# A change to a kernel

A Trainium2 kernel in Tile for eight cores. Each change is traced through the code before it is run; then its result is given, and at the end why.

## The inputs

From the reference program:

~~~python
kernel_name = 'mk_xattn_seq_d1_seqx_r4_fa4a87'
_drawn_inputs = setup_float32
def setup_float32(seed: int=0):
    np.random.seed(seed)
    _w = jnp.asarray
    def _rec_inputs():
        import jax
        import jax.numpy as jnp
        _rk = jax.random.key(0)
        x = -0.000125 + 0.9999 * jax.random.normal(jax.random.fold_in(_rk, 1), (16, 128, 1024), jnp.float32)
        _lenS = 128 - jax.random.randint(jax.random.fold_in(_rk, 7), (16,), 0, max(1, 128 // 4) + 1, jnp.int32)
        _lenS2 = 128 - jax.random.randint(jax.random.fold_in(_rk, 8), (16,), 0, max(1, 128 // 4) + 1, jnp.int32)
        _ctx_4096P = jax.random.normal(jax.random.fold_in(_rk, 11), (16, 16, 1024), jnp.float32)
        _ctx_4096c = jax.random.dirichlet(jax.random.fold_in(_rk, 511), 0.3 * jnp.ones((16,), jnp.float32), (16, 128))
        _ctx_4096t = jnp.einsum('bsk,bkd->bsd', _ctx_4096c, _ctx_4096P)
        _ctx_4096t = _ctx_4096t * jax.lax.rsqrt(jnp.mean(jnp.square(_ctx_4096t)) + 1e-12) * 0.953939
        ctx_4096 = -1.52775e-05 + 0.999936 * (_ctx_4096t + 0.3 * jax.random.normal(jax.random.fold_in(_rk, 611), (16, 128, 1024), jnp.float32))
        return (x, ctx_4096)
    x, ctx_4096 = _rec_inputs()
    def _L0_xattn_setup():
        import jax, jax.numpy as jnp
        import numpy as np
        B, C, N, H = (16, 128, 1024, 8)
        key = jax.random.key(0)
        ks = jax.random.split(key, 10)
        s = 0.02
        return {'rgb_emb': jax.random.normal(ks[0], (B, C, N), jnp.float32), 'geo_emb': jax.random.normal(ks[1], (B, C, N), jnp.float32), 'wq_rgb': jax.random.normal(ks[2], (C, C), jnp.float32) * s, 'wk_rgb': jax.random.normal(ks[3], (C, C), jnp.float32) * s, 'wv_rgb': jax.random.normal(ks[4], (C, C), jnp.float32) * s, 'wq_point': jax.random.normal(ks[5], (C, C), jnp.float32) * s, 'wk_point': jax.random.normal(ks[6], (C, C), jnp.float32) * s, 'wv_point': jax.random.normal(ks[7], (C, C), jnp.float32) * s, 'proj_r2p': jax.random.normal(ks[8], (C, C), jnp.float32) * s, 'proj_p2r': jax.random.normal(ks[9], (C, C), jnp.float32) * s}
    _L0_xattn_all = _L0_xattn_setup()
    _L0_xattn_in = {k: v for k, v in _L0_xattn_all.items() if k in ('wq_rgb', 'wk_rgb', 'wv_rgb', 'wq_point', 'wk_point', 'wv_point', 'proj_r2p', 'proj_p2r')}
    del _L0_xattn_all
    return {'x': x, 'ctx_4096': ctx_4096, 'L0_xattn_wq_rgb': _L0_xattn_in['wq_rgb'], 'L0_xattn_wk_rgb': _L0_xattn_in['wk_rgb'], 'L0_xattn_wv_rgb': _L0_xattn_in['wv_rgb'], 'L0_xattn_wq_point': _L0_xattn_in['wq_point'], 'L0_xattn_wk_point': _L0_xattn_in['wk_point'], 'L0_xattn_wv_point': _L0_xattn_in['wv_point'], 'L0_xattn_proj_r2p': _L0_xattn_in['proj_r2p'], 'L0_xattn_proj_p2r': _L0_xattn_in['proj_p2r']}
def setup_float32(seed=0):
    import zlib
    import numpy as np
    out = dict(_drawn_inputs(seed))
    spreads = {}
    factors = {'L0_xattn_wq_rgb': 8.0,
     'L0_xattn_wk_rgb': 8.0,
     'L0_xattn_wv_rgb': 5.733,
     'L0_xattn_wq_point': 8.0,
     'L0_xattn_wk_point': 8.0,
     'L0_xattn_wv_point': 6.041,
     'L0_xattn_proj_r2p': 5.559,
     'L0_xattn_proj_p2r': 5.836}
    for name, (base, spread) in spreads.items():
        noise = np.random.default_rng([zlib.crc32(name.encode()), seed]).standard_normal(out[name].shape)
        drawn = base * np.exp(spread * noise) if base else spread * noise
        out[name] = jnp.asarray(drawn.astype(out[name].dtype))
    for name, factor in factors.items():
        out[name] = (out[name] * factor).astype(out[name].dtype)
    return out
def setup_inputs():
    return {k: jnp.asarray(v).astype(jnp.bfloat16) for k, v in setup_float32(0).items()}
~~~

## The kernel

This version passes the check below.

~~~python
import itertools
import concourse.bass as bass
import concourse.tile as tile
from concourse import mybir
from concourse.libnrt import PhysicalAddress, TRN2_NUM_CORES_PER_NODE
from concourse.replica_groups import get_dma_mask_from_physical, logical_to_physical_core_id
BF = mybir.dt.bfloat16
F32 = mybir.dt.float32
ACTF = mybir.ActivationFunctionType
ALU = mybir.AluOpType
AX = mybir.AxisListType
ENG = mybir.EngineType
C, N, D = 128, 1024, 16
NB = 2
HALF = 512
BIG = -(2.0 ** 100)
def input_shard_spec():
    return {
        "x": (("core_a", "core_b", "hbm"), None, None),
        "ctx_4096": (("core_a", "core_b", "hbm"), None, None),
    }
def kernel(tc, ins, outs):
    nc = tc.nc
    x, g, out = ins["x"], ins["ctx_4096"], outs[0]
    W = {k[len("L0_xattn_"):]: v for k, v in ins.items() if k.startswith("L0_xattn_")}
    sl = [slice(0, HALF), slice(HALF, N)]
    quads = [slice(32 * q, 32 * q + 32) for q in range(4)]
    with (
        tc.sbuf_pool(name="const", bufs=1) as cp,
        tc.sbuf_pool(name="data", bufs=1) as dp,
        tc.psum_pool(name="bank", bufs=1) as pp,
    ):
        recv = [[dp.tile([C, N], BF, name=f"recv{r}_{b}") for b in range(NB)] for r in range(1, 8)]
        flat_recv = [t for row in recv for t in row]
        xs = [dp.tile([C, N], BF, name=f"x{b}") for b in range(NB)]
        gs = [dp.tile([C, N], BF, name=f"g{b}") for b in range(NB)]
        ot = [[dp.tile([C, HALF], BF, name=f"o{b}_{h}") for h in range(2)] for b in range(NB)]
        wt = {k: cp.tile([C, C], BF, name=f"n_{k}") for k in
              ("wq_rgb", "wk_rgb", "wk_point", "wq_point", "proj_p2r", "proj_r2p", "wv_point", "wv_rgb")}
        ident = cp.tile([C, C], BF, name="ident")
        mask = cp.tile([C, 2 * D], BF, name="mask")
        mfull = cp.tile([C, C], BF, name="mfull")
        junk = cp.tile([C, HALF], BF, name="junk")
        QK = [cp.tile([C, C], BF, name=f"QK{i}") for i in range(2)]
        KQ = cp.tile([C, 2, C], BF, name="KQ")
        PT = cp.tile([C, 2, C], BF, name="PT")
        sums = ((0, 0), (0, 1), (1, 0))
        xg = {bh: cp.tile([C, HALF], BF, name=f"xg{bh[0]}{bh[1]}") for bh in sums}
        VT = cp.tile([C, 2, C], BF, name="VT")
        groups = [
            [(1, 0, 0)], [(2, 0, 0)], [(1, 0, 1)], [(4, 0, 0)], [(5, 0, 0), (6, 0, 0)], [(3, 0, 0), (4, 0, 1)],
            [(5, 0, 1), (7, 0, 0), (2, 0, 1)], [(3, 0, 1)], [(6, 0, 1)], [(7, 0, 1)],
            [(1, 1, 0)], [(2, 1, 0), (4, 1, 0), (1, 1, 1)], [(5, 1, 0), (6, 1, 0), (3, 1, 0)],
            [(4, 1, 1), (5, 1, 1), (7, 1, 0)], [(2, 1, 1), (3, 1, 1)], [(6, 1, 1)], [(7, 1, 1)],
        ]
        sem_of = {p: i for i, gr in enumerate(groups) for p in gr}
        uid = itertools.count()
        def bank(i, shape, dt=F32):
            return pp.tile(shape, dt, name=f"bank{next(uid)}", offset=i * 2048)
        def dcopy(dst, src):
            nc.vector.tensor_copy(dst, src)
        def acopy(dst, src):
            nc.scalar.copy(dst, src)
        class Batch:
            def __init__(self, b):
                self.b = b
                t = lambda shape, nm, dt=BF: dp.tile(shape, dt, name=f"{nm}_{b}")
                self.xT = [t([C, 4, C], f"xT{h}") for h in range(2)]
                self.gT = ([t([C, 4, C], f"gT{h}") for h in range(2)] if b else
                           [t([C, 4, 4, 32], f"gT{h}") for h in range(2)])
                self.M = t([C, C], "M")
                self.T = [t([C, C], f"T{i}") for i in range(2)]
                self.nm = [t([C, 1], f"nm{i}", F32) for i in range(2)]
                self.ssum = [t([C, 1], f"ss{i}", F32) for i in range(2)]
                self.rs = [t([C, 1], f"rs{i}", F32) for i in range(2)]
                self.A = [t([C, 2 * D], f"A{i}") for i in range(2)]
                self.At = [t([C, 2 * D], f"At{i}") for i in range(2)]
                self.B = [t([C, C], f"B{i}") for i in range(2)]
                self.V = [[t([C, HALF], f"V{i}{h}") for h in range(2)] for i in range(2)]
                self.po, self.po_bank, self.pc, self.addend = {}, {}, {}, {}
            def tr(self, which, lo, n, bk):
                src = (xs, gs)[which][self.b]
                p = bank(bk, [C, n, C], BF)
                for k in range(n):
                    nc.tensor.transpose(p[:, k, :], src[:, (lo + k) * C:(lo + k + 1) * C], ident[:])
                return p
            def tr_rows(self, which, lo, rows, bks, pre=0):
                src = (xs, gs)[which][self.b]
                nt = C // rows // len(bks)
                ps = [bank(bk, [C, nt, 2 * HALF], BF) for bk in bks]
                for k in range(-pre, 4):
                    for r in range(C // rows):
                        rs = slice(rows * r, rows * r + rows)
                        d, t = ((512, junk[rs, 0:C]) if k < 0 else
                                (k * rows, src[rs, (lo + k) * C:(lo + k + 1) * C]))
                        nc.tensor.transpose(ps[r // nt][:, r % nt, d:d + rows], t, ident[rs, rs])
                return [p[:, :, 0:4 * rows].rearrange("p r (k q) -> p k r q", q=rows) for p in ps]
            def mm_M(self, pms, lo, n):
                for p, cs in zip(pms, (slice(0, 80), slice(80, C))):
                    for k in range(lo, lo + n):
                        nc.tensor.matmul(p[:], lhsT=self.xT[k // 4][:, k % 4, :], rhs=self.gT[k // 4][:, k % 4, cs],
                                         start=(k == 0), stop=(k == 7))
            def mm_M2(self, pms, lo, n):
                for p, qs in zip(pms, (slice(0, 3), slice(3, 4))):
                    for k in range(lo, lo + n):
                        nc.tensor.matmul(p[:], lhsT=self.xT[k // 4][:, k % 4, :], rhs=self.gT[k // 4][:, qs, k % 4, :],
                                         start=(k == 0), stop=(k == 7))
            def mm_T(self, i, bk):
                p = bank(bk, [C, C])
                nc.tensor.matmul(p[:], lhsT=self.M[:], rhs=QK[i][:], start=True, stop=True)
                return p
            def mm_mask(self, bk):
                p = bank(bk, [C, 2 * D])
                nc.tensor.matmul(p[:], lhsT=ident[:], rhs=mask[:], start=True, stop=False)
                return p
            def mm_S(self, i, p, masked=True):
                for q in quads:
                    if not masked:
                        nc.tensor.matmul(p[q, :], lhsT=ident[:, q], rhs=mask[:], start=True, stop=False)
                    l, r = (self.T[0][:, q], KQ[:, 0, q]) if i == 0 else (KQ[:, 1, q], self.T[1][:, q])
                    nc.tensor.matmul(p[q, :], lhsT=l, rhs=r, start=False, stop=True)
            def rmax(self, i, p):
                nc.vector.tensor_reduce(out=self.nm[i][:], in_=p[:], axis=AX.X, op=ALU.max, negate=True)
            def exp(self, i, p):
                nc.scalar.activation(out=self.A[i][:], in_=p[:], func=ACTF.Exp, bias=self.nm[i][:],
                                     accum_out=self.ssum[i][:])
            def tA(self, i):
                nc.vector.transpose(self.At[i][:], self.A[i][:])
            def recip(self, i):
                nc.vector.reciprocal(self.rs[i][:], self.ssum[i][:])
            def mm_B(self, i, bk):
                p = bank(bk, [C, C])
                for q in quads:
                    nc.tensor.matmul(p[q, :], lhsT=self.At[i][q, :], rhs=PT[q, i, :], start=True, stop=True)
                return p
            def evB(self, i, p):
                if i == 0:
                    nc.vector.tensor_scalar_mul(self.B[0][:], p[:], self.rs[0][:])
                else:
                    nc.scalar.activation(out=self.B[1][:], in_=p[:], func=ACTF.Copy, scale=self.rs[1][:])
            def mm_V(self, i, h, bk, part=None, into=None):
                r_ = (part if isinstance(part, slice) else
                      slice(0, HALF) if part is None else slice(part * 256, part * 256 + 256))
                s_ = slice(h * HALF + r_.start, h * HALF + r_.stop)
                p = bank(bk, [C, s_.stop - s_.start]) if into is None else into
                dst = p[:] if into is None else p[:, r_]
                nc.tensor.matmul(dst, lhsT=VT[:, i, :], rhs=(gs, xs)[i][self.b][:, s_], start=True, stop=True)
                return p
            def evV(self, eng, i, h, p, part=None):
                s_ = (part if isinstance(part, slice) else
                      slice(0, HALF) if part is None else slice(part * 256, part * 256 + 256))
                eng(self.V[i][h][:, s_], p[:, s_] if p.shape[-1] == HALF else p[:])
            def piece(self, name, h, c0, c1, bk):
                self.pc[name] = (h, slice(c0, c1))
                self.po_bank[name] = bk
            def resid(self, name, bare_x=False):
                h, cs = self.pc[name]
                w = cs.stop - cs.start
                full = slice(h * HALF + cs.start, h * HALF + cs.stop)
                self.po[name] = bank(self.po_bank[name], [C, w])
                if (self.b, h) in sums:
                    srcs = (xg[self.b, h][:, cs],)
                elif bare_x:
                    srcs, self.addend[name] = (gs[self.b][:, full],), xs[self.b][:, full]
                else:
                    srcs = (xs[self.b][:, full], gs[self.b][:, full])
                for i, src in enumerate(srcs):
                    nc.tensor.matmul(self.po[name][:], lhsT=ident[:], rhs=src, start=(i == 0), stop=False)
            def mm_out(self, names, order=(0, 1)):
                for i in order:
                    for name in names:
                        h, cs = self.pc[name]
                        first = name not in self.po
                        if first:
                            self.po[name] = bank(self.po_bank[name], [C, cs.stop - cs.start])
                            self.addend[name] = xg[self.b, h][:, cs]
                        nc.tensor.matmul(self.po[name][:], lhsT=self.B[i][:], rhs=self.V[i][h][:, cs],
                                         start=first, stop=(i == order[1]))
            def ev_out(self, eng, name):
                h, cs = self.pc[name]
                if name in self.addend:
                    nc.vector.tensor_tensor(out=ot[self.b][h][:, cs], in0=self.po[name][:], in1=self.addend[name],
                                            op=ALU.add)
                else:
                    eng(ot[self.b][h][:, cs], self.po[name][:])
        def wtr(names, bk):
            p = bank(bk, [C, len(names), C], BF)
            for i, k in enumerate(names):
                nc.tensor.transpose(p[:, i, :], wt[k][:], ident[:])
            return p
        def fill(n, cols=256):
            for _ in range(n):
                nc.tensor.matmul(pj[:, 0:cols], lhsT=junk[:, 0:C], rhs=junk[:, 0:cols], start=True, stop=True)
        with tc.manual_schedule(engines={ENG.PE, ENG.DVE, ENG.Activation, ENG.SP, ENG.Pool}):
            nc.sync.dma_start(out=xs[0][:, sl[0]], in_=x[0, :, sl[0]])
            nc.sync.dma_start(out=gs[0][:, sl[0]], in_=g[0, :, sl[0]])
            nc.sync.dma_start(out=xs[0][:, sl[1]], in_=x[0, :, sl[1]])
            nc.sync.dma_start(out=gs[0][:, sl[1]], in_=g[0, :, sl[1]])
            for k in ("wq_rgb", "wk_rgb", "wk_point", "wq_point", "proj_p2r"):
                nc.sync.dma_start(out=wt[k][:], in_=W[k][:, :])
            nc.sync.dma_start(out=xs[1][:], in_=x[1, :, :])
            nc.sync.dma_start(out=gs[1][:], in_=g[1, :, :])
            nc.scalar.preload_act_table(ACTF.Exp)
            nc.vector.memset(junk[:], 0.0)
            nc.vector.memset(ident[:], 0.0)
            nc.vector.memset(mfull[:], 0.0)
            nc.gpsimd.affine_select(out=ident[:], in_=ident[:], compare_op=ALU.not_equal, fill=1.0, base=0,
                                    pattern=[[-1, C]], channel_multiplier=1)
            m4 = mfull[:].rearrange("p (a b) -> p a b", b=D)
            nc.gpsimd.affine_select(out=m4, in_=m4, compare_op=ALU.is_ge, fill=BIG, base=0,
                                    pattern=[[-D, 8], [0, D]], channel_multiplier=1)
            nc.gpsimd.affine_select(out=m4, in_=m4, compare_op=ALU.is_ge, fill=BIG, base=D - 1,
                                    pattern=[[D, 8], [0, D]], channel_multiplier=-1)
            for k in ("wv_rgb", "wv_point", "proj_r2p"):
                nc.gpsimd.dma_start(out=wt[k][:], in_=W[k][:, :])
            def add_residuals(b, h):
                nc.gpsimd.tensor_tensor(out=xg[b, h][:], in0=xs[b][:, sl[h]], in1=gs[b][:, sl[h]], op=ALU.add)
            add_residuals(0, 0)
            add_residuals(0, 1)
            with tc.collective(replica_groups=[list(range(8))], shared_outs=[t[:] for t in flat_recv], sems=len(groups)) as cc:
                add_residuals(1, 0)
                pj = bank(6, [C, HALF])
                fill(3, 512)
                fill(1, 384)
                for q in quads:
                    nc.vector.tensor_copy(mask[q, :], mfull[q, q])
                a = Batch(0)
                for p in ((0, 0, 0, 114, 0), (1, 0, 114, 396, 3), (5, 0, 396, 512, 1), (2, 1, 0, 288, 7), (3, 1, 288, 416, 4), (4, 1, 416, 512, 6)):
                    a.piece(*p)
                def rows_of(t, n):
                    return t.rearrange("p k (r q) -> p k r q", r=n)
                (p,) = a.tr_rows(0, 0, 64, (0,))
                dcopy(rows_of(a.xT[0][:], 2), p)
                p, p_ = a.tr_rows(1, 0, 64, (2, 3), 3)
                dcopy(a.gT[0][:, 0:2], p[:, :, 0].rearrange("p k (n q) -> p n k q", q=32))
                acopy(a.gT[0][:, 2:4], p_[:, :, 0].rearrange("p k (n q) -> p n k q", q=32))
                (p,) = a.tr_rows(0, 4, 64, (4,), 3)
                dcopy(rows_of(a.xT[1][:], 2), p)
                p, p_ = a.tr_rows(1, 4, 32, (0, 6), 3)
                acopy(a.gT[1][:, 0:2], p.rearrange("p k r q -> p r k q"))
                dcopy(a.gT[1][:, 2:4], p_.rearrange("p k r q -> p r k q"))
                pms = [bank(2, [C, 96]), bank(4, [C, 32])]
                pqk0 = wtr(("wq_rgb",), 3)
                dcopy(QK[0][:], pqk0[:, 0, :])
                a.mm_M2(pms, 0, 4)
                a.mm_M2(pms, 4, 4)
                dcopy(a.M[:, 0:96], pms[0][:])
                acopy(a.M[:, 96:C], pms[1][:])
                pqk1 = wtr(("wk_rgb",), 0)
                dcopy(QK[1][:], pqk1[:, 0, :])
                pv1 = wtr(("wv_rgb",), 5)
                acopy(VT[:, 1, :], pv1[:, 0, :])
                pv0 = wtr(("wv_point",), 1)
                dcopy(VT[:, 0, :], pv0[:, 0, :])
                pkq = wtr(("wk_point", "wq_point"), 6)
                nc.vector.tensor_scalar_mul(KQ[:, 0], pkq[:, 0, :], 0.25)
                s0 = a.mm_mask(7)
                ppt = bank(3, [C, 2, C], BF)
                nc.tensor.transpose(ppt[:, 1, :], wt["proj_r2p"][:], ident[:])
                t0 = [bank(2, [C, 80]), bank(4, [C, 48])]
                for p, cs in zip(t0, (slice(0, 80), slice(80, C))):
                    nc.tensor.matmul(p[:], lhsT=a.M[:], rhs=QK[0][:, cs], start=True, stop=True)
                nc.tensor.transpose(ppt[:, 0, :], wt["proj_p2r"][:], ident[:])
                t1 = a.mm_T(1, 0)
                va, vb = slice(0, 384), slice(384, HALF)
                v10a = a.mm_V(1, 0, 5, va)
                acopy(a.T[0][:, 0:80], t0[0][:])
                dcopy(a.T[0][:, 80:C], t0[1][:])
                acopy(a.T[1][:], t1[:])
                nc.vector.tensor_scalar_mul(KQ[:, 1], pkq[:, 1, :], 0.25)
                dcopy(PT[:], ppt[:])
                a.mm_S(0, s0)
                s1 = bank(2, [C, 2 * D])
                a.mm_S(1, s1, False)
                a.evV(acopy, 1, 0, v10a, va)
                a.rmax(0, s0)
                a.rmax(1, s1)
                v10b = a.mm_V(1, 0, 4, vb)
                a.evV(dcopy, 1, 0, v10b, vb)
                v00 = a.mm_V(0, 0, 1)
                v11 = a.mm_V(1, 1, 6)
                v01 = bank(5, [C, HALF])
                a.mm_V(0, 1, 5, 0, v01)
                a.exp(0, s0)
                a.exp(1, s1)
                a.tA(0)
                a.recip(0)
                a.tA(1)
                a.recip(1)
                b0 = a.mm_B(0, 7)
                b1 = a.mm_B(1, 2)
                a.mm_V(0, 1, 5, 1, v01)
                a.resid(1)
                a.resid(3)
                a.evV(acopy, 0, 0, v00)
                a.evB(0, b0)
                a.evB(1, b1)
                for j in (slice(0, 288), slice(288, HALF)):
                    a.evV(dcopy, 1, 1, v11, j)
                    a.evV(acopy, 0, 1, v01, j)
                a.mm_out((0, 1, 5))
                a.mm_out((2,), (1, 0))
                a.mm_out((3,), (1, 0))
                a.resid(4)
                a.mm_out((4,), (1, 0))
                c = Batch(1)
                for p in ((0, 0, 0, 124, 0), (1, 0, 124, 388, 1), (5, 0, 388, 512, 6), (2, 1, 0, 256, 4), (3, 1, 256, 512, 5)):
                    c.piece(*p)
                px0 = [c.tr(0, 2 * j, 2, (2, 5)[j]) for j in range(2)]
                pg0 = [c.tr(1, 2 * j, 2, (0, 1)[j]) for j in range(2)]
                px1 = [c.tr(0, 4 + 2 * j, 2, (3, 7)[j]) for j in range(2)]
                pg1 = [c.tr(1, 4 + lo, n, bk) for lo, n, bk in ((0, 2, 6), (2, 1, 2), (3, 1, 0))]
                a.ev_out(dcopy, 0)
                a.ev_out(acopy, 1)
                a.ev_out(dcopy, 5)
                a.ev_out(dcopy, 2)
                a.ev_out(acopy, 3)
                a.ev_out(acopy, 4)
                dcopy(c.xT[0][:, 0:2, :], px0[0][:])
                acopy(c.xT[0][:, 2:4, :], px0[1][:])
                dcopy(c.gT[0][:, 0:2, :], pg0[0][:])
                acopy(c.gT[0][:, 2:4, :], pg0[1][:])
                dcopy(c.xT[1][:, 0:2, :], px1[0][:])
                acopy(c.xT[1][:, 2:4, :], px1[1][:])
                dcopy(c.gT[1][:, 0:2, :], pg1[0][:])
                dcopy(c.gT[1][:, 2:3, :], pg1[1][:])
                acopy(c.gT[1][:, 3:4, :], pg1[2][:])
                v10 = bank(4, [C, HALF])
                c.mm_V(1, 0, 4, 0, v10)
                c.evV(acopy, 1, 0, v10, 0)
                pms = [bank(5, [C, 80]), bank(1, [C, 48])]
                for lo in (0, 4, 6, 7):
                    c.mm_M(pms, lo, {0: 4, 4: 2}.get(lo, 1))
                acopy(c.M[:, 0:80], pms[0][:])
                dcopy(c.M[:, 80:C], pms[1][:])
                c.mm_V(1, 0, 4, 1, v10)
                c.evV(acopy, 1, 0, v10, 1)
                v00 = c.mm_V(0, 0, 6)
                c.evV(dcopy, 0, 0, v00)
                s0 = c.mm_mask(3)
                s1 = c.mm_mask(7)
                t0 = c.mm_T(0, 0)
                t1 = c.mm_T(1, 1)
                v11 = c.mm_V(1, 1, 5)
                acopy(c.T[0][:], t0[:])
                acopy(c.T[1][:], t1[:])
                c.mm_S(0, s0)
                c.mm_S(1, s1)
                v01a = c.mm_V(0, 1, 2, 0)
                c.evV(acopy, 1, 1, v11, 0)
                c.rmax(0, s0)
                c.rmax(1, s1)
                c.resid(2, True)
                v01b = c.mm_V(0, 1, 6, 1)
                c.resid(1)
                c.exp(0, s0)
                c.exp(1, s1)
                c.tA(0)
                c.recip(0)
                c.tA(1)
                c.recip(1)
                c.evV(acopy, 1, 1, v11, 1)
                c.evV(acopy, 0, 1, v01b, 1)
                b0 = c.mm_B(0, 3)
                b1 = c.mm_B(1, 7)
                c.resid(3)
                c.evB(0, b0)
                c.evV(dcopy, 0, 1, v01a, 0)
                c.evB(1, b1)
                c.mm_out((0, 1, 5))
                c.mm_out((2, 3))
                c.ev_out(dcopy, 0)
                c.ev_out(acopy, 1)
                c.ev_out(dcopy, 5)
                c.ev_out(dcopy, 2)
                c.ev_out(acopy, 3)
                for arm in tc.SwitchCoreId([ENG.Pool, ENG.SP], n=TRN2_NUM_CORES_PER_NODE):
                    cc.wait_entry_barrier(synchronizes=[])
                    rank = arm.logical % 8
                    base = arm.logical - rank
                    tgt = PhysicalAddress.from_phys(logical_to_physical_core_id(base, arm.node_id_4, trn_type="TRN2"))
                    if rank == 0:
                        waited = set()
                        def wait(r, b, h):
                            i = sem_of[(r, b, h)]
                            if i in waited:
                                return
                            waited.add(i)
                            n = 0
                            for r_, b_, h_ in groups[i]:
                                src = logical_to_physical_core_id(base + r_, arm.node_id_4, trn_type="TRN2")
                                n += get_dma_mask_from_physical(src, tgt.phys).bit_count()
                            cc.wait_inc(cc.sems[i], n,
                                        acquire=[recv[r_ - 1][b_][:, sl[h_]] for r_, b_, h_ in groups[i]])
                        def store(eng, r, b, h):
                            if r:
                                wait(r, b, h)
                            src = recv[r - 1][b][:, sl[h]] if r else ot[b][h][:]
                            eng.dma_start(out=out[r * NB + b, :, sl[h]], in_=src)
                        sp, pl = nc.sync, nc.gpsimd
                        for eng, r, b, h in (
                            (sp, 0, 0, 0), (sp, 0, 0, 1), (sp, 1, 0, 0), (sp, 2, 0, 0), (pl, 1, 0, 1), (sp, 4, 0, 0),
                            (pl, 5, 0, 0), (pl, 6, 0, 0), (sp, 3, 0, 0), (pl, 4, 0, 1), (sp, 5, 0, 1), (pl, 7, 0, 0),
                            (sp, 2, 0, 1), (sp, 3, 0, 1), (sp, 6, 0, 1), (sp, 0, 1, 0),
                            (pl, 7, 0, 1), (sp, 0, 1, 1), (sp, 1, 1, 0), (sp, 2, 1, 0), (pl, 4, 1, 0), (sp, 1, 1, 1),
                            (sp, 5, 1, 0), (pl, 6, 1, 0), (sp, 3, 1, 0), (pl, 4, 1, 1), (sp, 5, 1, 1), (pl, 7, 1, 0),
                            (pl, 2, 1, 1), (sp, 3, 1, 1), (sp, 6, 1, 1), (sp, 7, 1, 1),
                        ):
                            store(eng, r, b, h)
                    else:
                        mask_e = get_dma_mask_from_physical(arm.pa.phys, tgt.phys)
                        for b in range(NB):
                            for h in range(2):
                                cc.remote_dma(recv[rank - 1][b][:, sl[h]], ot[b][h][:],
                                              remote_sem=cc.sems[sem_of[(rank, b, h)]],
                                              pid=tgt.pnc, routing_id=tgt.rid, dma_engine_mask=mask_e)
            nc.sync.keepalive_nop([nc.sync.lower_ap(t[:]) for t in flat_recv])
            nc.sync.clobber_nop([nc.sync.lower_ap(t[:]) for row in ot for t in row])
~~~

## The check

Each version is built for the chip and then run in the instruction-level simulator with its race detector on. The run must end, and the outputs must be finite and agree with the reference within bounds. A version can fail by a data race, a semaphore race, a deadlock, NaN or inf, wrong values, a read of memory that it has not written, or a refusal by the build. The simulator fills memory that was never written with NaN and refuses most reads of bytes that still belong to an earlier tile. Tile gives a tile its slot at its first write; tiles of one tag take their slots in the order in which the code first writes them, while other ready work may be reordered; a deadlock over slots is found when the kernel is built.

## Change 1, to the kernel above

~~~diff
--- before.py
+++ after.py
@@ -262,7 +262,7 @@
                     nc.tensor.matmul(p[:], lhsT=a.M[:], rhs=QK[0][:, cs], start=True, stop=True)
                 nc.tensor.transpose(ppt[:, 0, :], wt["proj_p2r"][:], ident[:])
                 t1 = a.mm_T(1, 0)
-                va, vb = slice(0, 384), slice(384, HALF)
+                va, vb = slice(0, 352), slice(352, HALF)
                 v10a = a.mm_V(1, 0, 5, va)
                 acopy(a.T[0][:, 0:80], t0[0][:])
                 dcopy(a.T[0][:, 80:C], t0[1][:])
@@ -293,9 +293,10 @@
                 a.resid(1)
                 a.resid(3)
                 a.evV(acopy, 0, 0, v00)
+                a.evV(dcopy, 1, 1, v11, slice(0, 36))
                 a.evB(0, b0)
                 a.evB(1, b1)
-                for j in (slice(0, 288), slice(288, HALF)):
+                for j in (slice(36, 288), slice(288, HALF)):
                     a.evV(dcopy, 1, 1, v11, j)
                     a.evV(acopy, 0, 1, v01, j)
                 a.mm_out((0, 1, 5))
~~~

### Trace

1. The hunks, in order.
 - Hunk 1: `va, vb` become `slice(0, 352)` and `slice(352, HALF)`. This touches the PSUM tiles `v10a` (bank 5) and `v10b` (bank 4) and the SBUF tile `V[1][0]` of batch 0.
 - Hunk 2, first part: a new VectorE copy `a.evV(dcopy, 1, 1, v11, slice(0, 36))`, from bank 6 into `V[1][1]`, ahead of `evB(0, b0)`.
 - Hunk 2, second part: the loop's first slice changes from `slice(0, 288)` to `slice(36, 288)`. Its body has two lines, one for `v11` into `V[1][1]` and one for `v01` into `V[0][1]`.

2. Hunk 1, widths. `mm_V(1, 0, 5, va)` has a slice `part`, so `r_` is 0:352, `s_` is 0:352, and the tile is `bank(5, [C, 352])`: 1408 bytes, inside one 2 KiB bank. `dst = p[:]` is 352 columns, equal to the moving operand. `evV` sees `p.shape[-1]` of 352, not 512, and takes `p[:]` into `V[1][0][:, 0:352]`. For `vb`, `s_` is 352:512, the tile is 160 columns in bank 4, and the copy lands in `V[1][0][:, 352:512]`. Does the pair cover 0:512? 352 + 160 = 512, with no gap. Both readers use the same names `va` and `vb`, so no stale constant remains. Closed.

3. Hunk 1, banks. Bank 5 is next taken by `v01 = bank(5, [C, HALF])`, whose first matmul must follow the ScalarE copy of `v10a`. Bank 4 held `t0[1]`, read by `dcopy(a.T[0][:, 80:C], t0[1][:])` before `v10b` is written. The tile release supplies both waits, and neither the order nor the bank numbers changed. Closed.

4. The new copy, operands. `v11` comes from `a.mm_V(1, 1, 6)` with `part=None`, so it is `[C, 512]` and `evV` takes `p[:, 0:36]` into `V[1][1][:, 0:36]`. VectorE reads fp32 PSUM and writes bf16 SBUF, which is legal: one PSUM input, and the narrow output is in SBUF. Its VectorE neighbours are the reciprocal `a.recip(1)` before and `evB(0, b0)` after; neither touches these bytes. On ScalarE `evV(acopy, 0, 0, v00)` reads bank 1, a different bank. Could TensorE be writing bank 6 at that time? The next bank 6 tile is piece 4, first written by `a.resid(4)`, after the loop's reads of `v11`. Closed.

5. The loop, first trip, j = 36:288. `a.evV(dcopy, 1, 1, v11, j)` writes `V[1][1][:, 36:288]`, joining the new copy at column 36. `a.evV(acopy, 0, 1, v01, j)` uses the same `j`, so it writes `V[0][1][:, 36:288]`. Second and last trip, j = 288:512: both tiles get 288:512. Totals: `V[1][1]` has 36 + 252 + 224 = 512 columns. `V[0][1]` has 252 + 224 = 476. Who writes `V[0][1][:, 0:36]`?

6. Search for that writer. The two `mm_V(0, 1, 5, ...)` calls write the PSUM tile `v01`, not SBUF. The new line has indices 1, 1, so it fills `V[1][1]` only. The line `a.evV(acopy, 0, 0, v00)` fills `V[0][0]`. Batch 1's copies go to separate tiles, since names end in `_{b}`. No write of `V01_0` columns 0:36 exists.

7. Who reads them? `a.piece` sets piece 2 to `(1, slice(0, 288))`. `a.mm_out((2,), (1, 0))` first multiplies by `V[1][1][:, 0:288]`, complete, then for i = 0 runs `lhsT=self.B[0][:]`, `rhs=self.V[0][1][:, 0:288]`. Columns 0 to 35 of that moving operand are unwritten on every partition. Pieces 3 and 4 read 288:416 and 416:512, which are written.

8. What do the bytes hold? Is the space inherited from an earlier tile? The `data` pool has one buffer per distinct name and is opened with the others at the top, so `V01_0` has its own bytes with no earlier owner. They hold the simulator's NaN fill. Tile has other writers of the tile to wait on, so no missing dependency stops the matmul; it runs and adds NaN into columns 0:36 of piece 2 in bank 7.

9. Onward: `ev_out(dcopy, 2)` adds `xg` (set as the addend in `mm_out`) to NaN and writes NaN to `ot[0][1][:, 0:36]`. This is stored by rank 0 and sent by ranks 1 to 7. Semaphore counts, groups and `remote_dma` calls are unchanged, so nothing hangs.

10. Weighing. One fault, certain on every schedule and on all eight cores: `V[0][1][:, 0:36]` lost its copy because the shortened `j` serves two tiles. The root is a never-written read; since the bytes are fresh and NaN-filled, not another tile's, the symptom expected first is NaN in piece 2's accumulation, then in the output. A report of the read itself is the less likely label.

Verdict before the run: it produces NaN or inf (chance of passing: 2 in 100).

### Result

The version read memory that it had not written, or went out of bounds.

~~~text
concourse.bass_interp.WorkerFailure: Worker process crashed during simulation: 1 (exit code 1), 2 (exit code 1), 3 (exit code 1), 4 (exit code 1), 5 (exit code 1), 6 (exit code 1), 7 (exit code 1), 8 (exit code 1)
Worker 1 raised RuntimeError: Attempt to read data for sbuf tensor V01_0_209 (id: 68) accessed memory that's partially uninitialized
(The other workers' errors are in this exception's `raised`, and on stderr.)
~~~

## Trying a fix

Steps 5 to 7 of the trace found this fault: `V01_0` in the message is batch 0's `V[0][1]`, whose columns 0:36 nobody writes once the shared `j` starts at 36, while piece 2 reads 0:288. The repair must restore that `v01` copy and keep the split of `v11`.

~~~diff
--- before.py
+++ after.py
@@ -297,7 +297,7 @@
                 a.evB(0, b0)
                 a.evB(1, b1)
-                for j in (slice(36, 288), slice(288, HALF)):
+                for j, k in ((slice(36, 288), slice(0, 288)), (slice(288, HALF), slice(288, HALF))):
                     a.evV(dcopy, 1, 1, v11, j)
-                    a.evV(acopy, 0, 1, v01, j)
+                    a.evV(acopy, 0, 1, v01, k)
                 a.mm_out((0, 1, 5))
                 a.mm_out((2,), (1, 0))
~~~

The `v01` copies again cover 0:288 and 288:512, and the `v11` copies cover 0:36, 36:288 and 288:512, so every column that pieces 2, 3 and 4 read is written. Both matmuls into `v01` precede its copies, so the wider read is of written PSUM. Banks, tile sizes and counts stay. The 352 and 160 column split of `v10a` and `v10b` is complete. A second hidden fault seems unlikely. Chance of passing: 95 in 100.

The patched version passed the check.

The pass confirms that giving `v01` its own slices `slice(0, 288)` and `slice(288, HALF)` cures the fault; the patched version was not run on a chip. The early copy of `v11` columns 0:36 and the 352/160 split both stay, so no part of the change is given up and no order is added. Neither hunk was tested alone.

## Why change 1 failed

The rule that decides the case comes from the message: the simulator refuses most reads that touch unwritten bytes of a tile, this one among them, even where most of the range is written. The message does not name the instruction. By the code it is the i = 0 matmul of piece 2: nothing else reads columns 0:36 of this tile, as pieces 3 and 4 start at 288 and 416.

Before the change, the first slice started at 0 and so protected both copies in the loop.

A chip's result would be unreliable too (not run): by the code, those 36 columns never receive the value projection, so the product uses whatever SBUF holds.

The trace in hindsight. The trace had the right cause but the wrong first symptom. Step 5 decided it, by counting the columns of `V[0][1]`; steps 6 and 7 hold as well.

Step 8 is false at "it runs and adds NaN into columns 0:36 of piece 2": the simulator stopped at a read of the partly unwritten tile. Step 9's path, "writes NaN to `ot[0][1][:, 0:36]`", was therefore not reached. Step 10 is false at "A report of the read itself is the less likely label": that report is the one printed.

The trace named no second fault, and the pass of the patched version showed none.

To carry over. When a copy is split and part of it moved earlier, check every statement in a loop that shares the trimmed slice, and add up each destination's columns separately against the ranges its readers use.
